# A change to a kernel

A Trainium2 kernel in Tile. Each change is traced through the code before it is run; then its result is given, and at the end why.

## The inputs

The reference program's inputs, by name, type and shape:

~~~text
L0_attn_x: float32 [16, 256, 128]
L0_attn_W_in: float32 [128, 256]
L0_attn_conv_x_w: float32 [4, 1, 128]
L0_attn_conv_x_b: float32 [128]
L0_attn_conv_z_w: float32 [4, 1, 128]
L0_attn_conv_z_b: float32 [128]
L0_attn_W_xdbl: float32 [128, 96]
L0_attn_W_dt: float32 [64, 128]
L0_attn_inv_dt: float32 [128]
L0_attn_D: float32 [128]
L0_attn_W_out: float32 [256, 128]
L0_attn_b_out: float32 [128]
L0_ffn_Wqkv: float32 [6, 128, 3072]
L0_ffn_q_scale: float32 [6, 64]
L0_ffn_k_scale: float32 [6, 64]
L0_ffn_Wo: float32 [6, 1024, 128]
L0_ffn_ln_g: float32 [6, 128]
L0_ffn_ln_b: float32 [6, 128]
L0_ffn_W1: float32 [6, 128, 682]
L0_ffn_b1: float32 [6, 682]
L0_ffn_W2: float32 [6, 341, 128]
L0_ffn_b2: float32 [6, 128]
~~~

## The kernel

This version passes the check below.

~~~python
from contextlib import ExitStack
import concourse.bass as bass
import concourse.tile as tile
from concourse import mybir
from concourse._compat import with_exitstack
from concourse.masks import make_identity
FP = mybir.dt.float32
BF = mybir.dt.bfloat16
I32 = mybir.dt.int32
AF = mybir.ActivationFunctionType
ALU = mybir.AluOpType
AX = mybir.AxisListType
B, L, DM = 16, 256, 128
NT = B * L
DEPTH = 6
H, DH, W = 16, 64, 32
NP = H // 2
DI = 341
CH = [(0, 128), (128, 128), (256, DI - 256)]
NS, DTR = 16, 64
G = 512
NG = NT // G
NB = L // 128
VW = DH + 1
@with_exitstack
def tile_kernel(ctx: ExitStack, tc: tile.TileContext, a, out):
    nc = tc.nc
    PSUM = bass.MemoryType.PSUM
    const = ctx.enter_context(tc.tile_pool(name="const", bufs=1))
    wts = ctx.enter_context(tc.tile_pool(name="wts", bufs=1))
    p = ctx.enter_context(tc.tile_pool(name="at", bufs=1))
    ff = ctx.enter_context(tc.tile_pool(name="ff", bufs=1))
    mb = ctx.enter_context(tc.tile_pool(name="mb", bufs=1))
    far = ctx.enter_context(tc.tile_pool(name="far", bufs=2, space=bass.MemoryType.DRAM))
    pst = ctx.enter_context(tc.tile_pool(name="pst", bufs=1, space=PSUM))
    psz = ctx.enter_context(tc.tile_pool(name="psz", bufs=2, space=PSUM))
    where = dict(q="b", k="b", v="c", qT="c", kT="a", s="c", w="b", av="a", o="a", h="cab")
    def pair(name, which):
        return pst.tile([128, 1024], FP, name=name, tag=which)
    def bank(name):
        return psz.tile([128, G], FP, name=name, tag="z")
    xT = const.tile([128, B, L + 1], FP, name="xT")
    nc.gpsimd.memset(xT[64:128, :, 0:1], 0.0)
    halves = ((slice(0, 64), 0), (slice(64, 128), 1))
    x_rows = a["x"].rearrange("(n p) d -> p n d", p=128)
    out_rows = out.rearrange("(n p) d -> p n d", p=128)
    ident = const.tile([128, 128], FP, name="ident")
    make_identity(nc, ident)
    mhalf = const.tile([128, 4], FP, name="mhalf")
    nc.gpsimd.memset(mhalf, -0.5)
    wqkv_of, wo_of, ffw_of, qks_of, tab_of = {}, {}, {}, {}, {}
    def load_wqkv(layer, i):
        w = wts.tile([128, H * DH], FP, name="wqkv", bufs=4)
        nc.sync.dma_start(out=w, in_=a["Wqkv"][layer, :, i * 1024 : (i + 1) * 1024])
        wqkv_of[layer, i] = w
    def load_qks(layer):
        qks = wts.tile([128, 4 * DH], FP, name="qks")
        nc.sync.dma_start(out=qks, in_=a["qks"][layer].partition_broadcast(128))
        qks_of[layer] = qks
    def load_first(g):
        xt = ff.tile([128, 4, DM], FP, name="first", bufs=2)
        nc.sync.dma_start(out=xt, in_=x_rows[:, 4 * g : 4 * g + 4, :])
        return xt
    first_rows = [load_first(0)]
    load_wqkv(0, 0)
    load_qks(0)
    load_wqkv(0, 1)
    first_rows.append(load_first(1))
    rot = const.tile([128, NB, 4, DH], FP, name="rot")
    nc.scalar.dma_start(out=rot, in_=a["rot"])
    mask_f = ff.tile([128, 3, 64], FP, name="mask_f", tag="gl", bufs=2)
    nc.scalar.dma_start(out=mask_f, in_=a["mask"])
    mp = const.tile([128, 5], FP, name="mp")
    w_in = ff.tile([128, 2 * DM], FP, name="w_in", tag="gl", bufs=2)
    taps = p.tile([128, 4, 2 * DM], FP, name="taps", tag="o")
    w_xd = const.tile([128, DTR + 2 * NS], FP, name="w_xd")
    w_dt = const.tile([DTR, DM], FP, name="w_dt")
    w_out = const.tile([128, 2, DM], FP, name="w_out")
    lnp = const.tile([128, 2, DEPTH], FP, name="lnp")
    b1 = const.tile([128, DEPTH, 6], FP, name="b1")
    b2 = const.tile([128, DEPTH], FP, name="b2")
    for to, what in (
        (taps, a["taps"].partition_broadcast(128)),
        (w_in, a["W_in"]),
        (mp, a["mp"]),
        (w_xd, a["W_xdbl"]),
        (w_dt, a["W_dt"]),
        (w_out, a["W_out"].rearrange("(c p) m -> p c m", p=128)),
        (lnp, a["ln"]),
        (b1, a["b1"]),
        (b2, a["b2"]),
    ):
        nc.sync.dma_start(out=to, in_=what)
    mask = const.tile([128, 3, 64], BF, name="mask")
    ident_h = const.tile([128, 128], BF, name="ident_h")
    w_conv = const.tile([128, 4, 2 * DM], FP, name="w_conv")
    twice = const.tile([128, 1], FP, name="twice")
    def make_constants():
        nc.vector.tensor_tensor(twice, mp[:, 2:3], mp[:, 2:3], ALU.add)
        nc.vector.tensor_copy(ident_h, ident)
        nc.vector.tensor_copy(mask, mask_f)
        nc.vector.tensor_tensor(
            w_conv, taps, w_in.unsqueeze(1).to_broadcast([128, 4, 2 * DM]), ALU.mult
        )
    def load_wo(layer):
        wo = wts.tile([128, NP, DM], FP, name="wo")
        nc.sync.dma_start(out=wo, in_=a["Wo"][layer].rearrange("(c p) m -> p c m", p=128))
        wo_of[layer] = wo
    def load_ffn_weights(layer):
        w1 = wts.tile([128, 2 * DI], FP, name="w1")
        nc.sync.dma_start(out=w1, in_=a["W1"][layer])
        w2 = wts.tile([128, 3, DM], FP, name="w2")
        for c, (c0, n) in enumerate(CH):
            nc.sync.dma_start(out=w2[0:n, c, :], in_=a["W2"][layer, c0 : c0 + n, :])
        ffw_of[layer] = w1, w2
    def make_tab(layer):
        tab = wts.tile([128, NB, 4 * DH], FP, name="tab", bufs=2)
        nc.vector.tensor_tensor(
            tab,
            rot.rearrange("p n f d -> p n (f d)"),
            qks_of[layer].unsqueeze(1).to_broadcast([128, NB, 4 * DH]),
            ALU.mult,
        )
        tab_of[layer] = tab
    def bn_rows(pool, mv, xt, which):
        for i in which:
            st = pool.tile([128, 6], FP, name="st", bufs=2)
            nc.vector.bn_stats(st, xt[:, i, :])
            nc.vector.bn_aggr(mv[:, i, :], st)
    def row_rstd(pool, mv):
        rstd = pool.tile([128, 4], FP, name="rstd", bufs=2)
        nc.gpsimd.tensor_scalar(rstd, mv[:, :, 1], 1e-5, None, ALU.add)
        nc.gpsimd.tensor_tensor(rstd, rstd, mhalf, ALU.pow)
        return rstd
    def row_stats(pool, xt):
        mv = pool.tile([128, 4, 2], FP, name="mv", bufs=2)
        bn_rows(pool, mv, xt, range(4))
        return mv, row_rstd(pool, mv)
    def normed(to, xt, mv, rstd):
        for i in range(4):
            nc.vector.tensor_scalar(
                to[:, i, :], xt[:, i, :], mv[:, i, 0:1], rstd[:, i : i + 1],
                ALU.subtract, ALU.mult,
            )
    def turned(xt, name):
        pt = bank(name)
        for i in range(4):
            nc.tensor.transpose(pt[:, i * 128 : (i + 1) * 128], xt[:, i, :], ident)
        return pt
    xn_of = {}
    def first_norm(g):
        if len(first_rows) <= g:
            first_rows.append(load_first(g))
        xt = first_rows[g]
        yield
        stats = row_stats(ff, xt)
        yield
        normed(xt, xt, *stats)
        yield
        pt = turned(xt, "pt1")
        xn_of[g] = far.tile([128, G], FP, name="xn", bufs=NG)
        for hh, o in halves:
            at = xT[hh, 2 * g : 2 * g + 2, o : o + L]
            nc.scalar.copy(at, pt[hh].rearrange("p (s t) -> p s t", s=2))
            nc.sync.dma_start(out=xn_of[g][hh].rearrange("p (s t) -> p s t", s=2), in_=at)
        yield
    pads = [const.tile([128, 2, L + 3], FP, name=f"pad{i}") for i in range(2)]
    for t in pads:
        nc.gpsimd.memset(t[:, :, 0:1], 0.0)
        nc.gpsimd.memset(t[:, :, L + 1 : L + 3], 0.0)
    s_of = {}
    def before_scan(g, to):
        pad = pads[g % 2]
        nc.sync.dma_start(
            out=pad[:, :, 1 : L + 1], in_=xn_of[g].rearrange("p (s t) -> p s t", s=2)
        )
        yield
        cvs = []
        for half in range(2):
            pz = bank("pz")
            for k in range(4):
                nc.tensor.matmul(
                    pz.rearrange("p (s t) -> p s t", s=2),
                    w_conv[:, k, half * 128 : (half + 1) * 128],
                    pad[:, :, k : k + L],
                    start=(k == 0),
                    stop=(k == 3),
                )
            cv = mb.tile([128, G], FP, name=f"cv{half}")
            nc.scalar.activation(cv, pz, AF.Identity, bias=mp[:, half : half + 1])
            cvs.append(cv)
            yield
        for cv in cvs:
            nc.scalar.activation(cv, cv, AF.Silu)
        u, z = cvs
        to["z"] = far.tile([128, G], FP, name="z")
        nc.sync.dma_start(out=to["z"], in_=z)
        yield
        pl = bank("pl")
        nc.tensor.matmul(pl[0 : DTR + 2 * NS], w_xd, u, start=True, stop=True)
        low = mb.tile([DTR + 2 * NS, G], FP, name="low", tag="w")
        nc.scalar.copy(low, pl[0 : DTR + 2 * NS])
        rows = to["rows"] = far.tile([2, NS, G], FP, name="rows")
        nc.sync.dma_start(
            out=rows.rearrange("r n t -> (r n) t"), in_=low[DTR : DTR + 2 * NS]
        )
        yield
        pd = bank("pd")
        nc.tensor.matmul(pd, w_dt, low[0:DTR], start=True, stop=True)
        delta = mb.tile([128, G], FP, name="v", bufs=2)
        nc.scalar.activation(delta, pd, AF.Softplus, bias=twice)
        yield
        du = mb.tile([128, G], FP, name="du", bufs=2)
        nc.vector.tensor_tensor(du, delta, u, ALU.mult)
        nc.gpsimd.memset(delta[:, L : L + 1], 1e30)
        y = mb.tile([128, G], FP, name="y", bufs=2)
        nc.vector.tensor_scalar_mul(y, u, mp[:, 3:4])
        to.update(delta=delta, du=du, y=y)
        yield
    of, bc, dA, hs = {}, {}, {}, {}
    now = [None, None]
    def bring():
        g, n = now
        if n + 2 < NS:
            bc[n + 2] = mb.tile([128, 2, G], FP, name="bc", bufs=3)
            nc.sync.dma_start(
                out=bc[n + 2], in_=of[g]["rows"][:, n + 2, :].partition_broadcast(128)
            )
        if n == NS - 1:
            of[g]["zt"] = mb.tile([128, G], FP, name="z", tag="w")
            nc.sync.dma_start(out=of[g]["zt"], in_=of[g]["z"])
    def weigh():
        g, n = now
        if 0 < n <= NS:
            y = of[g]["y"]
            nc.gpsimd.tensor_tensor(hs[n - 1], bc[n - 1][:, 1, :], hs[n - 1], ALU.mult)
            nc.gpsimd.tensor_tensor(y, y, hs[n - 1], ALU.add)
    def advance():
        g, n = now
        if 0 <= n < NS:
            hs[n] = mb.tile([128, G], FP, name="hs", bufs=2)
            nc.vector.tensor_tensor_scan(
                hs[n], dA[n], bc[n][:, 0, :], 0.0, ALU.mult, ALU.add
            )
    def decay():
        g, n = now
        if 0 <= n + 1 < NS:
            dA[n + 1] = mb.tile([128, G], FP, name="dA", bufs=2)
            nc.scalar.activation(dA[n + 1], of[g]["delta"], AF.Exp, scale=-float(n + 2))
    def drive():
        g, n = now
        if 0 <= n + 1 < NS:
            nc.gpsimd.tensor_tensor(
                bc[n + 1][:, 0, :], bc[n + 1][:, 0, :], of[g]["du"], ALU.mult
            )
    def put_out():
        g, n = now
        if n == NS + 1:
            y = of[g]["y"]
            po = bank("po")
            nc.tensor.matmul(po, w_out[:, 0, :], y, start=True, stop=False)
            nc.tensor.matmul(po, w_out[:, 1, :], of[g]["zt"], start=False, stop=True)
            nc.scalar.activation(y, po, AF.Identity, bias=mp[:, 4:5])
            s_of[g] = far.tile([128, G], FP, name="s", bufs=NG)
            nc.sync.dma_start(out=s_of[g], in_=y)
    def feed_forward(layer, g):
        if g == 0:
            load_ffn_weights(layer)
        w1, w2 = ffw_of[layer]
        yield
        yield
        pt = bank("pt1")
        for i in range(4):
            c0 = (i % NB) * 128
            nc.tensor.transpose(
                pt[:, i * 128 : (i + 1) * 128], xT[:, 2 * g + i // NB, c0 : c0 + 128], ident
            )
        pt = pt.rearrange("p (n d) -> p n d", n=4)
        stats = row_stats(ff, pt)
        yield
        xt = ff.tile([128, 4, DM], FP, name="xt")
        normed(xt, pt, *stats)
        yield
        yield
        pt = turned(xt, "pt1")
        xn = ff.tile([128, G], FP, name="xn")
        nc.scalar.activation(
            xn, pt, AF.Identity,
            bias=lnp[:, 1, layer : layer + 1], scale=lnp[:, 0, layer : layer + 1],
        )
        yield
        yield
        yield
        u = ff.tile([128, 3, G], FP, name="u")
        for c, (c0, n) in enumerate(CH):
            ph = pair("ph", where["h"][c])
            for i in range(2):
                nc.tensor.matmul(
                    ph[0:n, i * G : (i + 1) * G],
                    w1[:, i * DI + c0 : i * DI + c0 + n],
                    xn,
                    start=True,
                    stop=True,
                )
            gl = ff.tile([128, G], FP, name="gl", bufs=2)
            nc.scalar.activation(
                gl[0:n], ph[0:n, G : 2 * G], AF.Gelu, bias=b1[0:n, layer, 3 + c : 4 + c]
            )
            nc.vector.scalar_tensor_tensor(
                u[0:n, c, :],
                ph[0:n, 0:G],
                b1[0:n, layer, c : c + 1],
                gl[0:n],
                ALU.add,
                ALU.mult,
            )
        yield
        yield
        po = bank("po")
        for c, (c0, n) in enumerate(CH):
            nc.tensor.matmul(po, w2[0:n, c, :], u[0:n, c, :], start=(c == 0), stop=(c == 2))
        for hh, o in halves:
            res = xT[hh, 2 * g : 2 * g + 2, o : o + L]
            nc.vector.scalar_tensor_tensor(
                res,
                po[hh].rearrange("p (s t) -> p s t", s=2),
                b2[hh, layer : layer + 1],
                res,
                ALU.add,
                ALU.add,
            )
        if layer == DEPTH - 1:
            ending.append(g)
        yield
    def end(g):
        xr = ff.tile([128, 4, DM], FP, name="xr", tag="xt")
        nc.sync.dma_start(out=xr, in_=x_rows[:, 4 * g : 4 * g + 4, :])
        sT = ff.tile([128, G], FP, name="sT", tag="gl", bufs=2)
        nc.sync.dma_start(out=sT, in_=s_of[g])
        sg = ff.tile([128, 2, L], FP, name="xn")
        for hh, o in halves:
            nc.scalar.activation(sg[hh], xT[hh, 2 * g : 2 * g + 2, o : o + L], AF.Silu)
        sg = sg.rearrange("p s t -> p (s t)")
        nc.vector.tensor_tensor(sg, sg, sT, ALU.mult)
        pt = bank("pt1")
        for i in range(4):
            cc = slice(i * 128, (i + 1) * 128)
            nc.tensor.transpose(pt[:, cc], sg[:, cc], ident)
        nc.vector.tensor_tensor(xr, pt.rearrange("p (n d) -> p n d", n=4), xr, ALU.add)
        nc.sync.dma_start(out=out_rows[:, 4 * g : 4 * g + 4, :], in_=xr)
    BL = B * NB
    blocks = [dict(layer=n // BL, s=n % BL // NB, blk=n % NB) for n in range(DEPTH * BL)]
    vts = [const.tile([128, 2, NP, VW], FP, name=f"vt{i}") for i in range(NB)]
    v2s = [const.tile([128, 4, NP * VW], FP, name=f"v2{i}") for i in range(NB)]
    kTs = [const.tile([128, NP, W + L], FP, name=f"kT{i}") for i in range(2)]
    for t in vts:
        nc.gpsimd.memset(t[:, :, :, DH : DH + 1], 1.0)
    for o in (0, 64):
        nc.gpsimd.memset(v2s[0][o : o + W, 0, :], 0.0)
    for t in kTs:
        nc.gpsimd.memset(t[:, :, 0:W], 0.0)
    def product(n, i, pq):
        b = blocks[n]
        layer, s, blk = b["layer"], b["s"], b["blk"]
        wq = wqkv_of[layer, i]
        xb = xT[:, s, blk * 128 : (blk + 1) * 128]
        for c in range(2):
            cc = slice(c * 512, (c + 1) * 512)
            nc.tensor.matmul(pq[:, cc], xb, wq[:, cc], start=True, stop=True)
        if n % BL == BL - 1 and i < 2 and layer + 1 < DEPTH:
            load_wqkv(layer + 1, i + 1)
        return pq
    def project(n, i):
        blocks[n]["pq", i] = product(n, i, pair("pq", where["qk"[i] if n >= 3 else "qw"[i]]))
    def square(n, i):
        b = blocks[n]
        b["sq", i] = p.tile([128, 1024], FP, name="sq", bufs=2)
        nc.scalar.activation(b["sq", i], b["pq", i], AF.Square)
    def table(n, i, j):
        b = blocks[n]
        return tab_of[b["layer"]][:, b["blk"], (2 * i + j) * DH : (2 * i + j + 1) * DH]
    def rotate(n, i):
        b = blocks[n]
        t1 = b["qk", i] = p.tile([128, 1024], FP, name="t1", bufs=6)
        nc.vector.tensor_tensor(
            t1.rearrange("p (h d) -> p h d", h=H),
            b["pq", i].rearrange("p (h d) -> p h d", h=H),
            table(n, i, 0).unsqueeze(1).to_broadcast([128, H, DH]),
            ALU.mult,
        )
    def rotate2(n, i):
        b = blocks[n]
        t2 = b["t2", i] = p.tile([128, 1024], FP, name="t2", bufs=2)
        nc.vector.tensor_tensor(
            t2.rearrange("p (h f d) -> p h f d", h=H, f=2),
            b["pq", i].rearrange("p (h f d) -> p h f d", h=H, f=2)[:, :, ::-1, :],
            table(n, i, 1).rearrange("p (f d) -> p f d", f=2)
            .unsqueeze(1)
            .to_broadcast([128, H, 2, DH // 2]),
            ALU.mult,
        )
    def add(n, i):
        b = blocks[n]
        nc.gpsimd.dma_start(out=b["qk", i], in_=b["t2", i], accum_op=ALU.add)
    def values(n):
        blocks[n]["pv"] = product(n, 2, pair("pq", where["v"]))
    def hand_out(n):
        b = blocks[n]
        blk, pq = b["blk"], b["pv"]
        vt = vts[blk]
        nc.scalar.copy(
            vt[:, :, :, 0:DH].rearrange("p r c d -> p c r d"),
            pq.rearrange("p (c r d) -> p c r d", c=NP, r=2),
        )
        vt = vt.rearrange("p r c d -> p r (c d)")
        v2 = v2s[blk]
        for r in range(2):
            o = r * 64
            if blk:
                before = vts[blk - 1].rearrange("p r c d -> p r (c d)")
                nc.sync.dma_start(out=v2[o : o + W, 0, :], in_=before[96:128, r, :])
            nc.sync.dma_start(out=v2[o + W : o + 64, 0, :], in_=vt[0:W, r, :])
            for j in range(1, 4):
                nc.sync.dma_start(
                    out=v2[o : o + 64, j, :], in_=vt[W * (j - 1) : W * (j + 1), r, :]
                )
    def lengths(n, i):
        b = blocks[n]
        if i == 0:
            b["ss"] = blocks[n - 1]["ss"] if n % 2 else p.tile([128, 4 * H], FP, name="ss", bufs=2)
        j = 2 * (n % 2) + i
        nc.vector.tensor_reduce(
            b["ss"][:, j * H : (j + 1) * H],
            b["sq", i].rearrange("p (h d) -> p h d", h=H),
            AX.X,
            ALU.add,
        )
    def guess(n):
        ss = blocks[n]["ss"]
        nc.vector.tensor_scalar_max(ss, ss, 1e-24)
        y = p.tile([128, 4 * H], FP, name="y", bufs=2)
        yi = y.bitcast(I32)
        nc.vector.tensor_scalar(yi, ss.bitcast(I32), 1, None, ALU.logical_shift_right)
        nc.vector.tensor_scalar(yi, yi, -1.0, float(0x5F3759DF), ALU.mult, ALU.add)
        blocks[n - 1]["inv"] = blocks[n]["inv"] = y
    def refine(n):
        ss, y = blocks[n]["ss"], blocks[n]["inv"]
        t = p.tile([128, 4 * H], FP, name="t", bufs=2)
        for _ in range(3):
            nc.gpsimd.tensor_tensor(t, y, y, ALU.mult)
            nc.gpsimd.tensor_tensor(t, t, ss, ALU.mult)
            nc.gpsimd.tensor_scalar(t, t, -0.5, 1.5, ALU.mult, ALU.add)
            nc.gpsimd.tensor_tensor(y, y, t, ALU.mult)
    def scale(n, i):
        b = blocks[n]
        j = 2 * (n % 2) + i
        t3 = b["qk", i].rearrange("p (h d) -> p h d", h=H)
        nc.gpsimd.tensor_tensor(
            t3,
            t3,
            b["inv"][:, j * H : (j + 1) * H].unsqueeze(2).to_broadcast([128, H, DH]),
            ALU.mult,
        )
    def transposed(of, pt):
        for c in range(NP):
            cc = slice(c * 128, (c + 1) * 128)
            nc.tensor.transpose(pt[:, cc], of[:, cc], ident)
        return pt
    def evict(to, pt):
        nc.scalar.copy(to, pt.rearrange("p (c t) -> p c t", c=NP))
    def turn(n, i):
        b = blocks[n]
        b["pt", i] = transposed(b["qk", i], pair("pt", where[("qT", "kT")[i]]))
    def turned_q(n):
        b = blocks[n]
        b["qT"] = p.tile([128, NP, 128], FP, name="qT")
        evict(b["qT"], b["pt", 0])
    def turned_k(n):
        b = blocks[n]
        blk = b["blk"]
        b["kT"] = kTs[b["s"] % 2]
        evict(b["kT"][:, :, W + blk * 128 : W + (blk + 1) * 128], b["pt", 1])
    def score(n):
        b = blocks[n]
        blk, qT, kT = b["blk"], b["qT"], b["kT"]
        pscore = b["ps"] = pair("pscore", where["s"])
        sc4 = pscore.rearrange("p (r c k) -> p r c k", r=2, c=NP)
        for j in range(4):
            for r in range(2):
                jj, ii = slice(j * W, (j + 1) * W), slice((j + r) % 4 * W, ((j + r) % 4 + 1) * W)
                nc.tensor.matmul(
                    sc4[jj, r],
                    ident_h[ii, ii],
                    mask[ii, r if blk == 0 else 2, :].unsqueeze(1).to_broadcast([W, NP, 64]),
                    start=True,
                    stop=False,
                    skip_group_check=True,
                )
        for c in range(NP):
            for j in range(4):
                jj = slice(j * W, (j + 1) * W)
                k0 = blk * 128 + j * W
                for r in range(2):
                    rr = slice(r * 64, (r + 1) * 64)
                    nc.tensor.matmul(
                        sc4[jj, r, c, :],
                        qT[rr, c, jj],
                        kT[rr, c, k0 : k0 + 64],
                        start=False,
                        stop=True,
                        skip_group_check=True,
                    )
    def greatest(n):
        b = blocks[n]
        pscore = b["ps"]
        top = b["top"] = p.tile([128, 2, NP], FP, name="top", bufs=2)
        nc.vector.tensor_reduce(
            top.rearrange("p r c -> p (r c)"),
            pscore.rearrange("p (h k) -> p h k", h=H),
            AX.X,
            ALU.max,
        )
    def subtract(n):
        b = blocks[n]
        at = b["at"] = p.tile([128, 1024], FP, name="at")
        nc.vector.tensor_tensor(
            at.rearrange("p (c r k) -> p r c k", c=NP, r=2),
            b["ps"].rearrange("p (r c k) -> p r c k", r=2, c=NP),
            b["top"].unsqueeze(3).to_broadcast([128, 2, NP, 64]),
            ALU.subtract,
        )
    def soften(n):
        at = blocks[n]["at"]
        nc.scalar.activation(at, at, AF.Exp)
    def turn_weights(n):
        b = blocks[n]
        b["pt", 2] = transposed(b["at"], pair("pt", where["w"]))
    def turned_weights(n):
        b = blocks[n]
        b["aT"] = p.tile([128, NP, 128], FP, name="aT")
        evict(b["aT"], b["pt", 2])
    def attend(n):
        b = blocks[n]
        aT, v2 = b["aT"], v2s[b["blk"]]
        b["pav"] = pair("pav", where["av"]).rearrange("p (r x) -> p r x", r=2)[:, :, 0 : 7 * VW]
        b["pav"] = b["pav"].rearrange("p r (c d) -> p r c d", c=7)
        b["pav7"] = [bank("pav7") for r in range(2)]
        for c in (7, 0, 1, 2, 3, 4, 5, 6):
            for j in range(4):
                jj = slice(j * W, (j + 1) * W)
                for r in range(2):
                    rr = slice(r * 64, (r + 1) * 64)
                    nc.tensor.matmul(
                        b["pav7"][r][jj, 0:VW] if c == 7 else b["pav"][jj, r, c, :],
                        aT[rr, c, jj],
                        v2[rr, j, c * VW : (c + 1) * VW],
                        start=True,
                        stop=True,
                    )
    def divide_last(n):
        b = blocks[n]
        o = b["o"] = p.tile([128, 1024], FP, name="o")
        o4 = o.rearrange("p (c r d) -> p r c d", c=NP, r=2)
        den = b["den"] = p.tile([128, 2, NP], FP, name="den", bufs=2)
        for r in range(2):
            last = b["pav7"][r]
            nc.vector.reciprocal(den[:, r, 7:8], last[:, DH : DH + 1])
            nc.scalar.activation(o4[:, r, 7, :], last[:, 0:DH], AF.Copy, scale=den[:, r, 7:8])
    def divide(n):
        b = blocks[n]
        o4 = b["o"].rearrange("p (c r d) -> p r c d", c=NP, r=2)
        den = b["den"]
        nc.vector.reciprocal(den[:, :, 0:7].unsqueeze(3), b["pav"][:, :, :, DH : DH + 1])
        nc.vector.tensor_tensor(
            o4[:, :, 0:7, :],
            b["pav"][:, :, :, 0:DH],
            den[:, :, 0:7].unsqueeze(3).to_broadcast([128, 2, 7, DH]),
            ALU.mult,
        )
    def turn_out(n):
        b = blocks[n]
        if b["blk"] == 0:
            b["oT"] = p.tile([128, NP, L], FP, name="oT")
        else:
            b["oT"] = blocks[n - 1]["oT"]
        b["pt", 3] = transposed(b["o"], pair("pt", where["o"]))
    def turned_out(n):
        b = blocks[n]
        t0 = b["blk"] * 128
        evict(b["oT"][:, :, t0 : t0 + 128], b["pt", 3])
    def close(n):
        b = blocks[n]
        wo = wo_of[b["layer"]]
        pw = b["pw"] = bank("pw")
        for c in range(NP):
            nc.tensor.matmul(
                pw[:, 0:L],
                wo[:, c, :],
                b["oT"][:, c, :],
                start=(c == 0),
                stop=(c == NP - 1),
            )
    def residual(n):
        b = blocks[n]
        pw = b["pw"]
        for hh, o in halves:
            res = xT[hh, b["s"], o : o + L]
            nc.vector.tensor_tensor(res, pw[hh, 0:L], res, ALU.add)
        blocks[n - 1] = blocks[n] = None
        if n % BL == BL - 1 and b["layer"] + 1 < DEPTH:
            load_wo(b["layer"] + 1)
    feeds, ending = [], []
    def clock():
        for g in range(NG):
            while "y" not in of[g]:
                yield None, None
            if g + 1 < NG:
                preparing.append(before_scan(g + 1, of.setdefault(g + 1, {})))
            for n in range(-2, NS + 2):
                yield g, n
    preparing = [before_scan(0, of.setdefault(0, {}))]
    scan = clock()
    def prepare():
        next(preparing[-1], None)
    def state(part):
        if now[1] is not None:
            part()
    def norms_on():
        for one in norms[1:]:
            next(one, None)
    def feed():
        if feeds:
            try:
                next(feeds[0])
            except StopIteration:
                feeds.pop(0)
    order = (
        (turn_weights, 0),
        (lengths, 3, 1),
        (guess, 3),
        (feed, None),
        (feed, None),
        (turned_weights, 0),
        (score, 1),
        (project, 4, 0),
        (square, 4, 0),
        (greatest, 1),
        (subtract, 1),
        (refine, 3),
        (attend, 0),
        (divide_last, 0),
        (values, 1),
        (soften, 1),
        (scale, 2, 0),
        (rotate, 4, 0),
        (rotate2, 4, 0),
        (prepare, None),
        (hand_out, 1),
        (divide, 0),
        (scale, 2, 1),
        (lengths, 4, 0),
        (state, None, drive),
        (norms_on, None),
        (project, 4, 1),
        (turn_out, 0),
        (square, 4, 1),
        (rotate, 4, 1),
        (turned_out, 0),
        (add, 4, 0),
        (rotate2, 4, 1),
        (feed, None),
        (turn, 2, 0),
        (state, None, decay),
        (turned_q, 2),
        (state, None, bring),
        (turn, 2, 1),
        (state, None, weigh),
        (close, 0),
        (state, None, put_out),
        (state, None, advance),
        (residual, 0),
        (turned_k, 2),
        (add, 4, 1),
    )
    last = DEPTH * BL - 1
    with tc.manual_schedule():
        norms = [first_norm(0), first_norm(1)]
        for _ in norms[0]:
            pass
        make_constants()
        make_tab(0)
        load_wqkv(0, 2)
        load_wo(0)
        for n in range(-4, last + 1):
            for g in range(2, NG):
                if n == 3 * g - 9:
                    norms.append(first_norm(g))
            layer = n // BL + 1
            if 0 < layer < DEPTH:
                if n % BL == BL // 2:
                    load_wqkv(layer, 0)
                    load_qks(layer)
                elif n % BL == BL // 2 + 4:
                    make_tab(layer)
            now[:] = next(scan, (None, None))
            for step, ahead, *args in order:
                if step in (guess, refine, close, residual) and (n + ahead) % 2 == 0:
                    continue
                if ahead is None:
                    step(*args)
                elif 0 <= n + ahead <= last:
                    step(n + ahead, *args)
            if ending:
                end(ending.pop(0))
            if n >= 0 and n % 4 == 3:
                feeds.append(feed_forward(n // BL, n % BL // 4))
        while feeds:
            feed()
        for g in ending:
            end(g)
def _constants():
    import numpy as np
    f = np.float32
    row, key = np.arange(128)[:, None] % W, np.arange(64)[None, :]
    seen = (key >= row) & (key <= row + W)
    first = seen & ((np.arange(128)[:, None] >= W) | (key >= W))
    mask = np.stack([first, np.roll(first, W, 0), seen], 1)
    mask = np.where(mask, f(0), f(-1e30)).astype(f)
    half = np.arange(0, DH, 2, dtype=f)
    inv_freq = f(1) / f(10000) ** (half / f(DH))
    t = np.arange(L, dtype=f)
    freqs = t[:, None] * inv_freq[None, :]
    freqs = np.concatenate([freqs, freqs], -1)
    base = (half + f(0.4 * DH)) / f(1.4 * DH)
    power = (t - f(L // 2)) / f(W // 2)
    scale = base[None, :] ** power[:, None]
    scale = np.concatenate([scale, scale], -1)
    cos, sin = np.cos(freqs), np.sin(freqs)
    sin = np.concatenate([-sin[:, : DH // 2], sin[:, DH // 2 :]], -1)
    inv = f(1) / scale
    inv = f(8) * inv
    rot = np.stack([cos * scale, sin * scale, cos * inv, sin * inv], 1).astype(f)
    rot = rot.reshape(NB, 128, 4, DH).transpose(1, 0, 2, 3)
    return np.ascontiguousarray(mask), np.ascontiguousarray(rot)
def _laid_out(i):
    import numpy as np
    def n(name):
        return np.asarray(i[name])
    mask, rot = _constants()
    qs, ks = n("L0_ffn_q_scale"), n("L0_ffn_k_scale")
    def halves_swapped(s):
        return np.concatenate([s[:, DH // 2 :], s[:, : DH // 2]], -1)
    b1 = np.zeros((128, DEPTH, 6), np.float32)
    for part in range(2):
        for c, (c0, m) in enumerate(CH):
            at = part * DI + c0
            b1[:m, :, 3 * part + c] = n("L0_ffn_b1")[:, at : at + m].T
    taps = np.concatenate([n(f"L0_attn_conv_{k}_w")[:, 0, :] for k in "xz"], 1)
    mp = [n(f"L0_attn_{k}")[:, None] for k in ("conv_x_b", "conv_z_b", "inv_dt", "D", "b_out")]
    arrays = {
        "x": n("L0_attn_x").reshape(NT, DM),
        "W_in": n("L0_attn_W_in"),
        "W_xdbl": n("L0_attn_W_xdbl"),
        "W_dt": n("L0_attn_W_dt"),
        "W_out": n("L0_attn_W_out"),
        "taps": taps,
        "mp": np.concatenate(mp, 1),
        "Wqkv": n("L0_ffn_Wqkv"),
        "Wo": n("L0_ffn_Wo"),
        "W1": n("L0_ffn_W1"),
        "W2": n("L0_ffn_W2"),
        "qks": np.concatenate([qs, halves_swapped(qs), ks, halves_swapped(ks)], 1),
        "ln": np.stack([n("L0_ffn_ln_g").T, n("L0_ffn_ln_b").T], 1),
        "b1": b1,
        "b2": n("L0_ffn_b2").T,
        "mask": mask,
        "rot": rot,
    }
    return {k: np.ascontiguousarray(v) for k, v in arrays.items()}
def kernel(**inputs):
    import concourse.bacc as bacc
    from concourse.bass_utils import run_bass_kernel_spmd as run
    nc = bacc.Bacc("TRN2", target_bir_lowering=False, num_devices=1, dynamic_dma_scratch_size=512)
    arrays = _laid_out(inputs)
    aps = {
        k: nc.dram_tensor(f"in_{k}", v.shape, mybir.dt.from_np(v.dtype), kind="ExternalInput").ap()
        for k, v in arrays.items()
    }
    out = nc.dram_tensor("out", (NT, DM), FP, kind="ExternalOutput").ap()
    with tile.TileContext(nc) as tc:
        tile_kernel(tc, aps, out)
    r = run(nc, [{f"in_{k}": v for k, v in arrays.items()}], core_ids=[0])
    return r.results[0]["out"].reshape(B, L, DM)
~~~

## The check

Each version is built for the chip and then run in the instruction-level simulator with its race detector on. The run must end, and the outputs must be finite and agree with the reference within bounds. A version can fail by a data race, a semaphore race, a deadlock, NaN or inf, wrong values, a read of memory that it has not written, or a refusal by the build. The simulator fills memory that was never written with NaN and refuses most reads of bytes that still belong to an earlier tile. Tile gives a tile its slot at its first write; tiles of one tag take their slots in the order in which the code first writes them, while other ready work may be reordered; a deadlock over slots is found when the kernel is built.

## Change 1, to the kernel above

~~~diff
--- before.py
+++ after.py
@@ -21,7 +21,6 @@
 G = 512
 NG = NT // G
 NB = L // 128
-VW = DH + 1
 @with_exitstack
 def tile_kernel(ctx: ExitStack, tc: tile.TileContext, a, out):
     nc = tc.nc
@@ -34,13 +33,16 @@
     far = ctx.enter_context(tc.tile_pool(name="far", bufs=2, space=bass.MemoryType.DRAM))
     pst = ctx.enter_context(tc.tile_pool(name="pst", bufs=1, space=PSUM))
     psz = ctx.enter_context(tc.tile_pool(name="psz", bufs=2, space=PSUM))
-    where = dict(q="b", k="b", v="c", qT="c", kT="a", s="c", w="b", av="a", o="a", h="cab")
+    where = dict(m="a", z1="a", z2="c", q="b", k="b", v="c", qT="c", kT="a", s="c", w="b", av="a", o="a", h="cab")
     def pair(name, which):
         return pst.tile([128, 1024], FP, name=name, tag=which)
     def bank(name):
         return psz.tile([128, G], FP, name=name, tag="z")
-    xT = const.tile([128, B, L + 1], FP, name="xT")
+    xflat = const.tile([128, W + B * (L + 1)], FP, name="xT")
+    xT = xflat[:, W:].rearrange("p (b t) -> p b t", b=B)
+    nc.gpsimd.memset(xflat[:, 0:W], 0.0)
     nc.gpsimd.memset(xT[64:128, :, 0:1], 0.0)
+    nc.gpsimd.memset(xT[0:64, :, L : L + 1], 0.0)
     halves = ((slice(0, 64), 0), (slice(64, 128), 1))
     x_rows = a["x"].rearrange("(n p) d -> p n d", p=128)
     out_rows = out.rearrange("(n p) d -> p n d", p=128)
@@ -48,11 +50,11 @@
     make_identity(nc, ident)
     mhalf = const.tile([128, 4], FP, name="mhalf")
     nc.gpsimd.memset(mhalf, -0.5)
-    wqkv_of, wo_of, ffw_of, qks_of, tab_of = {}, {}, {}, {}, {}
-    def load_wqkv(layer, i):
-        w = wts.tile([128, H * DH], FP, name="wqkv", bufs=4)
-        nc.sync.dma_start(out=w, in_=a["Wqkv"][layer, :, i * 1024 : (i + 1) * 1024])
-        wqkv_of[layer, i] = w
+    wqk_of, wvo_of, mix_of, ffw_of, qks_of, tab_of = {}, {}, {}, {}, {}, {}
+    def load_wqk(layer, i):
+        w = wts.tile([128, H * DH], FP, name="wqk", bufs=4)
+        nc.sync.dma_start(out=w, in_=a["Wqk"][layer, :, i * 1024 : (i + 1) * 1024])
+        wqk_of[layer, i] = w
     def load_qks(layer):
         qks = wts.tile([128, 4 * DH], FP, name="qks")
         nc.sync.dma_start(out=qks, in_=a["qks"][layer].partition_broadcast(128))
@@ -62,9 +64,9 @@
         nc.sync.dma_start(out=xt, in_=x_rows[:, 4 * g : 4 * g + 4, :])
         return xt
     first_rows = [load_first(0)]
-    load_wqkv(0, 0)
+    load_wqk(0, 0)
     load_qks(0)
-    load_wqkv(0, 1)
+    load_wqk(0, 1)
     first_rows.append(load_first(1))
     rot = const.tile([128, NB, 4, DH], FP, name="rot")
     nc.scalar.dma_start(out=rot, in_=a["rot"])
@@ -72,7 +74,7 @@
     nc.scalar.dma_start(out=mask_f, in_=a["mask"])
     mp = const.tile([128, 5], FP, name="mp")
     w_in = ff.tile([128, 2 * DM], FP, name="w_in", tag="gl", bufs=2)
-    taps = p.tile([128, 4, 2 * DM], FP, name="taps", tag="o")
+    taps = p.tile([128, 4, 2 * DM], FP, name="taps", tag="at", bufs=2)
     w_xd = const.tile([128, DTR + 2 * NS], FP, name="w_xd")
     w_dt = const.tile([DTR, DM], FP, name="w_dt")
     w_out = const.tile([128, 2, DM], FP, name="w_out")
@@ -102,10 +104,13 @@
         nc.vector.tensor_tensor(
             w_conv, taps, w_in.unsqueeze(1).to_broadcast([128, 4, 2 * DM]), ALU.mult
         )
-    def load_wo(layer):
-        wo = wts.tile([128, NP, DM], FP, name="wo")
-        nc.sync.dma_start(out=wo, in_=a["Wo"][layer].rearrange("(c p) m -> p c m", p=128))
-        wo_of[layer] = wo
+    def load_wvo(layer):
+        two = []
+        for name in ("WvT", "Wo"):
+            w = wts.tile([128, NP, DM], FP, name=name)
+            nc.sync.dma_start(out=w, in_=a[name][layer].rearrange("(c p) m -> p c m", p=128))
+            two.append(w)
+        wvo_of[layer] = two
     def load_ffn_weights(layer):
         w1 = wts.tile([128, 2 * DI], FP, name="w1")
         nc.sync.dma_start(out=w1, in_=a["W1"][layer])
@@ -350,28 +355,31 @@
         nc.sync.dma_start(out=out_rows[:, 4 * g : 4 * g + 4, :], in_=xr)
     BL = B * NB
     blocks = [dict(layer=n // BL, s=n % BL // NB, blk=n % NB) for n in range(DEPTH * BL)]
-    vts = [const.tile([128, 2, NP, VW], FP, name=f"vt{i}") for i in range(NB)]
-    v2s = [const.tile([128, 4, NP * VW], FP, name=f"v2{i}") for i in range(NB)]
     kTs = [const.tile([128, NP, W + L], FP, name=f"kT{i}") for i in range(2)]
-    for t in vts:
-        nc.gpsimd.memset(t[:, :, :, DH : DH + 1], 1.0)
-    for o in (0, 64):
-        nc.gpsimd.memset(v2s[0][o : o + W, 0, :], 0.0)
     for t in kTs:
         nc.gpsimd.memset(t[:, :, 0:W], 0.0)
-    def product(n, i, pq):
-        b = blocks[n]
-        layer, s, blk = b["layer"], b["s"], b["blk"]
-        wq = wqkv_of[layer, i]
-        xb = xT[:, s, blk * 128 : (blk + 1) * 128]
+    def mix(half):
+        n = now_at[0]
+        if n < 0 or n % BL:
+            return
+        layer = n // BL
+        wvT, wo = wvo_of[layer]
+        if half == 0:
+            mix_of[layer] = wts.tile([128, 2, NP, DM], FP, name="mix")
+        pm = pair("pm", where["m"]).rearrange("p (r c m) -> p r c m", r=2, c=4)
+        for i in range(4):
+            for r in range(2):
+                rr, c = slice(r * 64, (r + 1) * 64), 4 * half + i
+                nc.tensor.matmul(pm[:, r, i, :], wvT[rr, c, :], wo[rr, c, :], start=True, stop=True)
+        nc.scalar.copy(mix_of[layer][:, :, 4 * half : 4 * half + 4, :], pm)
+    def project(n, i):
+        b = blocks[n]
+        wq = wqk_of[b["layer"], i]
+        pq = b["pq", i] = pair("pq", where["qk"[i] if n >= 3 else "qw"[i]])
+        xb = xT[:, b["s"], b["blk"] * 128 : (b["blk"] + 1) * 128]
         for c in range(2):
             cc = slice(c * 512, (c + 1) * 512)
             nc.tensor.matmul(pq[:, cc], xb, wq[:, cc], start=True, stop=True)
-        if n % BL == BL - 1 and i < 2 and layer + 1 < DEPTH:
-            load_wqkv(layer + 1, i + 1)
-        return pq
-    def project(n, i):
-        blocks[n]["pq", i] = product(n, i, pair("pq", where["qk"[i] if n >= 3 else "qw"[i]]))
     def square(n, i):
         b = blocks[n]
         b["sq", i] = p.tile([128, 1024], FP, name="sq", bufs=2)
@@ -402,28 +410,16 @@
     def add(n, i):
         b = blocks[n]
         nc.gpsimd.dma_start(out=b["qk", i], in_=b["t2", i], accum_op=ALU.add)
-    def values(n):
-        blocks[n]["pv"] = product(n, 2, pair("pq", where["v"]))
-    def hand_out(n):
-        b = blocks[n]
-        blk, pq = b["blk"], b["pv"]
-        vt = vts[blk]
-        nc.scalar.copy(
-            vt[:, :, :, 0:DH].rearrange("p r c d -> p c r d"),
-            pq.rearrange("p (c r d) -> p c r d", c=NP, r=2),
-        )
-        vt = vt.rearrange("p r c d -> p r (c d)")
-        v2 = v2s[blk]
-        for r in range(2):
-            o = r * 64
-            if blk:
-                before = vts[blk - 1].rearrange("p r c d -> p r (c d)")
-                nc.sync.dma_start(out=v2[o : o + W, 0, :], in_=before[96:128, r, :])
-            nc.sync.dma_start(out=v2[o + W : o + 64, 0, :], in_=vt[0:W, r, :])
-            for j in range(1, 4):
-                nc.sync.dma_start(
-                    out=v2[o : o + 64, j, :], in_=vt[W * (j - 1) : W * (j + 1), r, :]
-                )
+    def windows(n):
+        b = blocks[n]
+        px = bank("px")
+        c0 = W + b["s"] * (L + 1) + b["blk"] * 128
+        for i in range(2):
+            nc.tensor.transpose(
+                px[:, i * 128 : (i + 1) * 128], xflat[:, c0 - i * W : c0 - i * W + 128], ident
+            )
+        b["xw"] = p.tile([128, 2, DM], FP, name="xw", bufs=2)
+        nc.scalar.copy(b["xw"].rearrange("p i d -> p (i d)"), px[:, 0:256])
     def lengths(n, i):
         b = blocks[n]
         if i == 0:
@@ -522,83 +518,70 @@
         )
     def subtract(n):
         b = blocks[n]
-        at = b["at"] = p.tile([128, 1024], FP, name="at")
+        at = b["at"] = p.tile([128, 1024], FP, name="at", bufs=2)
         nc.vector.tensor_tensor(
-            at.rearrange("p (c r k) -> p r c k", c=NP, r=2),
-            b["ps"].rearrange("p (r c k) -> p r c k", r=2, c=NP),
-            b["top"].unsqueeze(3).to_broadcast([128, 2, NP, 64]),
+            at.rearrange("p (f h k) -> p h f k", f=2, h=H),
+            b["ps"].rearrange("p (h f k) -> p h f k", h=H, f=2),
+            b["top"].rearrange("p r c -> p (r c)").unsqueeze(2).unsqueeze(3)
+            .to_broadcast([128, H, 2, W]),
             ALU.subtract,
         )
     def soften(n):
         at = blocks[n]["at"]
         nc.scalar.activation(at, at, AF.Exp)
-    def turn_weights(n):
-        b = blocks[n]
-        b["pt", 2] = transposed(b["at"], pair("pt", where["w"]))
-    def turned_weights(n):
-        b = blocks[n]
-        b["aT"] = p.tile([128, NP, 128], FP, name="aT")
-        evict(b["aT"], b["pt", 2])
+    def sums(n):
+        b = blocks[n]
+        den = b["den"] = p.tile([128, H], FP, name="den", bufs=2)
+        nc.vector.tensor_reduce(
+            den, b["at"].rearrange("p (f h k) -> p h f k", f=2, h=H), AX.XY, ALU.add
+        )
+        nc.vector.reciprocal(den, den)
+    def share(n):
+        b = blocks[n]
+        at = b["at"].rearrange("p (f h k) -> p f h k", f=2, h=H)
+        nc.gpsimd.tensor_tensor(
+            at, at, b["den"].unsqueeze(1).unsqueeze(3).to_broadcast([128, 2, H, W]), ALU.mult
+        )
+    def swap(n):
+        b = blocks[n]
+        b["aT"] = p.tile([128, 2, H * W], FP, name="aT")
+        nc.vector.transpose(b["aT"].rearrange("p f x -> p (f x)"), b["at"])
     def attend(n):
         b = blocks[n]
-        aT, v2 = b["aT"], v2s[b["blk"]]
-        b["pav"] = pair("pav", where["av"]).rearrange("p (r x) -> p r x", r=2)[:, :, 0 : 7 * VW]
-        b["pav"] = b["pav"].rearrange("p r (c d) -> p r c d", c=7)
-        b["pav7"] = [bank("pav7") for r in range(2)]
-        for c in (7, 0, 1, 2, 3, 4, 5, 6):
+        aT, xw = b["aT"], b["xw"]
+        b["pz"] = [pair("pz", where["z1"]), pair("pz", where["z2"])]
+        for f in (1, 0):
             for j in range(4):
                 jj = slice(j * W, (j + 1) * W)
-                for r in range(2):
-                    rr = slice(r * 64, (r + 1) * 64)
-                    nc.tensor.matmul(
-                        b["pav7"][r][jj, 0:VW] if c == 7 else b["pav"][jj, r, c, :],
-                        aT[rr, c, jj],
-                        v2[rr, j, c * VW : (c + 1) * VW],
-                        start=True,
-                        stop=True,
-                    )
-    def divide_last(n):
-        b = blocks[n]
-        o = b["o"] = p.tile([128, 1024], FP, name="o")
-        o4 = o.rearrange("p (c r d) -> p r c d", c=NP, r=2)
-        den = b["den"] = p.tile([128, 2, NP], FP, name="den", bufs=2)
-        for r in range(2):
-            last = b["pav7"][r]
-            nc.vector.reciprocal(den[:, r, 7:8], last[:, DH : DH + 1])
-            nc.scalar.activation(o4[:, r, 7, :], last[:, 0:DH], AF.Copy, scale=den[:, r, 7:8])
-    def divide(n):
-        b = blocks[n]
-        o4 = b["o"].rearrange("p (c r d) -> p r c d", c=NP, r=2)
-        den = b["den"]
-        nc.vector.reciprocal(den[:, :, 0:7].unsqueeze(3), b["pav"][:, :, :, DH : DH + 1])
-        nc.vector.tensor_tensor(
-            o4[:, :, 0:7, :],
-            b["pav"][:, :, :, 0:DH],
-            den[:, :, 0:7].unsqueeze(3).to_broadcast([128, 2, 7, DH]),
-            ALU.mult,
-        )
-    def turn_out(n):
-        b = blocks[n]
-        if b["blk"] == 0:
-            b["oT"] = p.tile([128, NP, L], FP, name="oT")
-        else:
-            b["oT"] = blocks[n - 1]["oT"]
-        b["pt", 3] = transposed(b["o"], pair("pt", where["o"]))
-    def turned_out(n):
-        b = blocks[n]
-        t0 = b["blk"] * 128
-        evict(b["oT"][:, :, t0 : t0 + 128], b["pt", 3])
+                lone = j == 0 and b["blk"] == 0
+                if f == 0 and lone:
+                    continue
+                nc.tensor.matmul(
+                    b["pz"][j // 2][:, j % 2 * 512 : (j % 2 + 1) * 512],
+                    xw[jj, 1 - f, :],
+                    aT[jj, f, :],
+                    start=(f == 1),
+                    stop=(f == 0 or lone),
+                )
+    def keep(n, i):
+        b = blocks[n]
+        if i == 0:
+            if b["blk"] == 0:
+                b["z"] = p.tile([128, H, L], FP, name="z")
+            else:
+                b["z"] = blocks[n - 1]["z"]
+        t0 = b["blk"] * 128 + i * 2 * W
+        nc.scalar.copy(
+            b["z"][:, :, t0 : t0 + 2 * W].rearrange("p h (j q) -> p j h q", j=2),
+            b["pz"][i].rearrange("p (j h q) -> p j h q", j=2, h=H),
+        )
     def close(n):
         b = blocks[n]
-        wo = wo_of[b["layer"]]
+        mixed = mix_of[b["layer"]].rearrange("p r c m -> p (r c) m")
         pw = b["pw"] = bank("pw")
-        for c in range(NP):
+        for h in range(H):
             nc.tensor.matmul(
-                pw[:, 0:L],
-                wo[:, c, :],
-                b["oT"][:, c, :],
-                start=(c == 0),
-                stop=(c == NP - 1),
+                pw[:, 0:L], mixed[:, h, :], b["z"][:, h, :], start=(h == 0), stop=(h == H - 1)
             )
     def residual(n):
         b = blocks[n]
@@ -607,9 +590,8 @@
             res = xT[hh, b["s"], o : o + L]
             nc.vector.tensor_tensor(res, pw[hh, 0:L], res, ALU.add)
         blocks[n - 1] = blocks[n] = None
-        if n % BL == BL - 1 and b["layer"] + 1 < DEPTH:
-            load_wo(b["layer"] + 1)
     feeds, ending = [], []
+    now_at = [0]
     def clock():
         for g in range(NG):
             while "y" not in of[g]:
@@ -635,37 +617,37 @@
             except StopIteration:
                 feeds.pop(0)
     order = (
-        (turn_weights, 0),
         (lengths, 3, 1),
         (guess, 3),
         (feed, None),
         (feed, None),
-        (turned_weights, 0),
+        (mix, None, 0),
+        (mix, None, 1),
+        (share, 0),
+        (windows, 0),
         (score, 1),
         (project, 4, 0),
         (square, 4, 0),
         (greatest, 1),
         (subtract, 1),
         (refine, 3),
+        (swap, 0),
         (attend, 0),
-        (divide_last, 0),
-        (values, 1),
+        (keep, 0, 0),
         (soften, 1),
         (scale, 2, 0),
         (rotate, 4, 0),
         (rotate2, 4, 0),
         (prepare, None),
-        (hand_out, 1),
-        (divide, 0),
+        (keep, 0, 1),
         (scale, 2, 1),
         (lengths, 4, 0),
         (state, None, drive),
         (norms_on, None),
         (project, 4, 1),
-        (turn_out, 0),
+        (sums, 1),
         (square, 4, 1),
         (rotate, 4, 1),
-        (turned_out, 0),
         (add, 4, 0),
         (rotate2, 4, 1),
         (feed, None),
@@ -689,19 +671,22 @@
             pass
         make_constants()
         make_tab(0)
-        load_wqkv(0, 2)
-        load_wo(0)
+        load_wvo(0)
         for n in range(-4, last + 1):
             for g in range(2, NG):
                 if n == 3 * g - 9:
                     norms.append(first_norm(g))
             layer = n // BL + 1
+            now_at[0] = n
             if 0 < layer < DEPTH:
                 if n % BL == BL // 2:
-                    load_wqkv(layer, 0)
+                    load_wqk(layer, 0)
                     load_qks(layer)
+                elif n % BL == BL // 2 + 2:
+                    load_wqk(layer, 1)
                 elif n % BL == BL // 2 + 4:
                     make_tab(layer)
+                    load_wvo(layer)
             now[:] = next(scan, (None, None))
             for step, ahead, *args in order:
                 if step in (guess, refine, close, residual) and (n + ahead) % 2 == 0:
@@ -765,7 +750,8 @@
         "W_out": n("L0_attn_W_out"),
         "taps": taps,
         "mp": np.concatenate(mp, 1),
-        "Wqkv": n("L0_ffn_Wqkv"),
+        "Wqk": n("L0_ffn_Wqkv")[:, :, 0 : 2 * H * DH],
+        "WvT": n("L0_ffn_Wqkv")[:, :, 2 * H * DH :].transpose(0, 2, 1),
         "Wo": n("L0_ffn_Wo"),
         "W1": n("L0_ffn_W1"),
         "W2": n("L0_ffn_W2"),
~~~

### Trace

1. Hunks in order.
   - `VW` goes.
   - `where` gains m="a", z1="a", z2="c".
   - `xT` becomes a view of `xflat`, 32 + 16·257 columns, with two new memsets.
   - `load_wqk` holds q and k only, four slots.
   - `taps` moves to tag "at", bufs=2.
   - `load_wvo` loads `WvT` and `Wo`.
   - `vts`/`v2s` go; `mix` builds per-head products in tag a.
   - `values`/`hand_out` give way to `windows` (bank z, `xw` bufs=2).
   - `at` is laid out (f h k), bufs=2.
   - `sums`, `share`, `swap`, a new `attend` (tags a and c), `keep` into `z` and a new `close` replace the weight transposes, `divide` and `turn_out`.
   - The order table, load times and host arrays follow.

2. Names. `wqkv_of`, `wo_of`, `product` and `VW` are used nowhere in what remains. `now_at = [0]` is bound before the loop calls `mix`. `(mix, None, 0)` calls `mix(0)`; `(keep, 0, 1)` calls `keep(n, 1)`. The arguments match.

3. Algebra of `mix`. `WvT` is (6, 1024, 128), its rows split as (c p), so `wvT[rr, c, :]` is [64, 128] for head 2c+r, and `wo[rr, c, :]` holds the same head's rows. The matmul gives Wv_h·Wo_h, [in, out]. `close` uses it as stationary with `z[:, h, :]`, [in, 256], so the output is [out, tokens], as `residual` wants. Head order in `mixed` is (r c). `ps` is (r c k) with 64 keys, read as (h f k), so h = 8r+c there too. The orders agree.

4. Does the window data line up? In `kT`, key column blk·128 + j·32 is token blk·128 + j·32 − 32 because of the W pad. So f=0 is the previous 32 tokens and f=1 the current 32. `xw[:, 0]` starts at c0 and `xw[:, 1]` at c0−32; `xw[jj, 1 - f, :]` picks shift 32 for f=0. For blk=1, j=0, f=0: columns 96..127 of the same sequence, correct. The one-token skew of features 64..127 is inside the columns, just as the old product read them.

5. Unwritten bytes in the shifted read? For s=0, blk=0, columns 0..31 of `xflat` are zeroed. For s=1, c0 = 32+257 = 289, and the read starts at 257, the tail of sequence 0, including its column L. Lower features there come from `memset(xT[0:64, :, L : L + 1])`, upper ones from `first_norm` at offset 1. All are finite. Those 32 rows are never used: `if f == 0 and lone: continue`. The skipped weights are exp of about −1e30, zero by the first-block mask.

6. Does `windows(n)` see x before the attention residual? `residual` runs at odd n, at the end of the iteration, for that sequence. `windows(n-1)` and `windows(n)` both stand earlier. The feed-forward write is later still. The new read of the neighbour's tail is only junk, and it lies in the same tile, whose accesses Tile orders.

7. `swap`. VectorE transposes independent 32×32 blocks. Block (j, f, h) of `at`, queries by keys, becomes keys by queries in place, so `aT[jj, f, :]` is [32 keys, (h q)], 512 wide. Both extents divide by 32. The Trainium skill does not limit this path to a narrower dtype than fp32.

8. PSUM in `attend`. K=32 at partitions 0, 32, 64, 96 makes four row tiles. The Trainium skill's PSUM page warns that different row tiles must not write one bank together. j=0 goes to a's first bank, 1 to a's second, 2 to c's first, 3 to c's second: one bank for each row tile, 512 fp32 each. f=1 starts, f=0 adds in the same bank and same row tile. The lone block-0 case has start and stop together. In `mix`, r selects both the 64-row tile and the bank; nothing accumulates, so a later start in that bank costs no data.

9. Could a pair slot deadlock under the manual order?
   - Tag a: `mix` is copied out twice before `attend`; z1 is read by `keep(0,0)`, before `turn(2,1)`.
   - Tag c: `pscore` is read by `greatest` and `subtract` before `attend`; z2 is read by `keep(0,1)` before the third feed and `turn(2,0)`.
   - Tag b: project(4,0) is read through `rotate2` before project(4,1).
   - The feed's h step, its ninth call, is the third position of n%4=2, after `keep(0,1)`, and empties its own pairs.
   
   Each earlier tile's last reader precedes the next first write.

10. Bank z, two slots. The feed's third call leaves `pt` live from the third position of n%4=0 to the next iteration's first feed. That is an even n, so no `close`; only `put_out` takes the other slot. `windows` comes after both feeds, and its `px` is copied at once. Even if `pw` and `po` met on an odd n, together they would fill only two. The removed `pav7` pair only lowers pressure.

11. SBUF slots. `at(n+1)` is written by `subtract` before `swap(n)`, so two live tiles fit bufs=2; `taps` is finished in `make_constants`. `aT(n)` follows `attend(n-1)` on its single slot. `z` is renewed at even n, after `close(n-1)`. `den(n+1)` comes after `share(n)`. `mix` is rewritten at n=32, after `close(31)`; `WvT`/`Wo` reload at n=20, after n=0 consumed them. `wqk(2,0)` at n=48 takes the layer 0 slot, last read at ahead 4 in n=27.

12. First trips. At n=−1 the score, `subtract`, `soften` and `sums` of block 0 run; at n=0 `mix`, then `share`, `windows`, `swap`, `attend`, `keep`. At n=1 `close` has both halves of `z`: t0 = 0, 64, 128, 192, each 64 wide, covering 256. At the last n=191, `blocks[190]["z"]` is still present because the clearing is in the later `residual`. A middle trip, n=33, uses the mix made at n=32.

13. Operands. `share` on GpSimd touches only SBUF. `subtract` has one PSUM input. `sums` reduces (f, k) of a [128,16,2,32] view to [128,16]. `keep` reads [2,16,32] contiguous and writes a strided view with three free dims. Space: −24960 for vt and v2, −4096 for o, −8192 for oT, against +16384 z, +8192 mix, +4096 WvT, +4096 at, +2048 xw, +128 xflat: a net fall of 2304 bytes.

14. Weighing. No fault was found. The riskiest new access is the four row tiles writing PSUM in `attend`, closed by `b["pz"][j // 2][:, j % 2 * 512 : ...]`, one bank each; next is the tail read at c0−32, closed by the two memsets and the `lone` skip. Some doubt stays on builder checks of the block transpose and the two-axis reduce. The forecast is a pass.

Verdict before the run: it passes the check (chance of passing: 87 in 100).

### Result

The version passed the check.

## Why change 1 passed

A near version deadlocked:

~~~text
DeadlockException: Deadlock detected!
Tile pm_608 (needed by I-609, InstMatmult from kernel.py::372) is waiting for a slot of tag 'a' of pool 'pst' (bufs=1); all of that tag's slots are held by pz_599.
If the tiles on a line above must be live at the same time, raise bufs= for their tag or give some of them another tag.
  line 775, in kernel: with tile.TileContext(nc) as tc:
~~~

From that version to this one:

~~~diff
--- before.py
+++ after.py
@@ -43,4 +43,5 @@
     nc.gpsimd.memset(xflat[:, 0:W], 0.0)
     nc.gpsimd.memset(xT[64:128, :, 0:1], 0.0)
+    nc.gpsimd.memset(xT[0:64, :, L : L + 1], 0.0)
     halves = ((slice(0, 64), 0), (slice(64, 128), 1))
     x_rows = a["x"].rearrange("(n p) d -> p n d", p=128)
@@ -622,4 +623,5 @@
         (feed, None),
         (mix, None, 0),
+        (mix, None, 1),
         (share, 0),
         (windows, 0),
@@ -632,5 +634,4 @@
         (swap, 0),
         (attend, 0),
-        (mix, None, 1),
         (keep, 0, 0),
         (soften, 1),
~~~

The easiest place to break was the single slot of tag a, which `mix`, `attend` and `turn(2, 1)` take in turn. The rule comes from the message: with `bufs=1`, a new tile of a tag waits until the held one is released.

The near version had `(mix, None, 1)` between `(attend, 0)` and `(keep, 0, 0)`. `attend` had put `pz` in tag a, and its reader, `keep(0, 0)`, came after `mix`. Within the scalar queue, `mix`'s `nc.scalar.copy` also stood before `keep`'s copy. So `pm_608` waited for `pz_599`, and the copy that would free `pz_599` stood behind `pm`'s own copy. The message names exactly this pair.

Here both `mix` steps stand before `(share, 0)`. Each `pm` is emptied by its own `nc.scalar.copy(mix_of[layer]..., pm)` before the next `pm` or `attend` takes the slot. `(keep, 0, 0)` follows `(attend, 0)` with no other user of tag a between them, and `turned_k` empties the last holder before the next iteration.

The added `memset(xT[0:64, :, L : L + 1], 0.0)` writes, for features 0..63, column 288 and its like, which the shifted read of `windows` takes in; a version with only that line missing is not run.

The trace in hindsight. Step 9 decided it: it ordered tag a as `mix`, `attend`, `keep(0,0)`, `turn(2,1)`, the order that the near version broke. It does not mention the hand-over from `turn(2,1)` through `turned_k` to the next `mix`, but its conclusion holds there too. Steps 5 and 8 closed the unwritten column and the row tiles' banks. Recounting the feed's ninth call, the net fall of 2304 bytes and the reload at n=48 gives the same numbers. The pass settles the doubt about the builder's checks of the block transpose and the two-axis reduce; it settles nothing about the chip.

To carry over. When a step that takes a single-slot PSUM tag is added to a manually ordered list, check that the previous holder's last reader stands before it, and that the new tile's own copy does not stand ahead of that reader on the same engine.
